# A change to a kernel

A Trainium2 kernel in raw Bass. Each change is traced through the code before it is run; then its result is given, and at the end why.

## The inputs

From the reference program:

~~~python
kernel_name = 'mk_prb_d1_jaxref_r4_d80e76'
~~~

The reference program's inputs, by name, type and shape:

~~~text
L0_attn_x: float32 [8, 1024, 256]
L0_attn_Wq: float32 [256, 512]
L0_attn_Wk: float32 [256, 512]
L0_attn_Wv: float32 [256, 256]
L0_attn_Wo: float32 [256, 256]
L0_attn_lambda_q1: float32 [16]
L0_attn_lambda_k1: float32 [16]
L0_attn_lambda_q2: float32 [16]
L0_attn_lambda_k2: float32 [16]
L0_attn_gamma: float32 [256]
L0_attn_beta: float32 [256]
L0_ffn_q_node_w: float32 [15, 256]
L0_ffn_q_node_b: float32 [15]
L0_ffn_q_w1: float32 [16, 256, 64]
L0_ffn_q_b1: float32 [16, 64]
L0_ffn_q_w2: float32 [16, 64, 256]
L0_ffn_q_b2: float32 [16, 256]
L0_ffn_k_node_w: float32 [15, 256]
L0_ffn_k_node_b: float32 [15]
L0_ffn_k_w1: float32 [16, 256, 64]
L0_ffn_k_b1: float32 [16, 64]
L0_ffn_k_w2: float32 [16, 64, 256]
L0_ffn_k_b2: float32 [16, 256]
L0_ffn_v_node_w: float32 [15, 256]
L0_ffn_v_node_b: float32 [15]
L0_ffn_v_w1: float32 [16, 256, 64]
L0_ffn_v_b1: float32 [16, 64]
L0_ffn_v_w2: float32 [16, 64, 256]
L0_ffn_v_b2: float32 [16, 256]
~~~

## The kernel

This version passes the check below. Parts that the changes do not touch are left out, as marked.

~~~python
import math
from contextlib import ExitStack
import numpy as np
import concourse.bass as bass
from concourse import mybir
F32 = mybir.dt.float32
BF16 = mybir.dt.bfloat16
ALU = mybir.AluOpType
ACT = mybir.ActivationFunctionType
AX = mybir.AxisListType
P = 128
BATCH, SEQ, DIM = 8, 1024, 256
KC = DIM // P
TT = SEQ // P
CH = 512
NCH = SEQ // CH
NFFF, LEAVES, NODES, LEAF_W, DEPTH = 3, 16, 15, 64, 4
HID = LEAVES * LEAF_W
HT = HID // P
BIG = 2.0 ** 100
HEADS, HD = 16, 16
PARTS = 4
SETS = BATCH * HEADS // 2
# ... lines 24 to 26 left out
KS = TERMS * HD
KM = KS + 3 * PARTS
RING = 4
STEPS = NCH * TT
SCALE = HD ** -0.5
LN_EPS = 1e-5
# ... lines 33 to 35 left out
    def __init__(self, base):
        self.base, self.at = base, 0
    def take(self, *shape, dt=F32):
        n = int(np.prod(shape))
        words = (n * (2 if dt == BF16 else 4) + 3) // 4
        words = (words + 7) // 8 * 8
        view = self.base[:, self.at:self.at + words]
        self.at += words
        if dt == BF16:
            view = view.bitcast(BF16)
        view = view[:, 0:n]
        if len(shape) > 1:
            names = "abcde"[:len(shape)]
            sizes = {k: v for k, v in zip(names, shape)}
            view = view.rearrange(f"p ({' '.join(names)}) -> p {' '.join(names)}", **sizes)
        return view
class Chain:
    def __init__(self, eng, sem, start=0):
        self.eng, self.sem, self.n = eng, sem, start
    def __call__(self, ins):
        ins.then_inc(self.sem, 1)
        self.n = self.n + 1
        self.eng.wait_ge(self.sem, self.n)
def rstd_newton(nc, link, out, var, guess, tmp):
    link(nc.vector.reciprocal(out, guess))
    link(nc.vector.tensor_tensor(tmp, out, out, ALU.mult))
    link(nc.vector.tensor_tensor(tmp, tmp, var, ALU.mult))
    link(nc.vector.tensor_scalar(tmp, tmp, -0.5, 1.5, ALU.mult, ALU.add))
    link(nc.vector.tensor_tensor(out, out, tmp, ALU.mult))
def ffn_stage(nc, ctx, base, ps, x, w, scratch):
    ar = Arena(base)
# ... lines 67 to 69 left out
    w1 = ar.take(NFFF, KC, HID)
    w2 = ar.take(NFFF, HT, DIM)
# ... lines 72 to 77 left out
    ident = ar.take(P)
# ... lines 79 to 81 left out
    qk = ar.take(2, KC, SEQ)
    v = ar.take(TT, DIM)
    prob = ar.take(2, SEQ)
    probT = ar.take(2, TT, P)
    ffn_out = ar.take(TT, DIM)
# ... lines 87 to 93 stand in the diff
    var_ready, guess_ready, xn_ready = sem("var_ready"), sem("guess_ready"), sem("xn_ready")
# ... lines 95 to 100 stand in the diff
    LINKS = 5 + 1 + 3 * TT
    assert A_PER % 4 == 0 and V_PER % 4 == 0
    units = [(f, c) for f in range(NFFF) for c in range(NCH)]
# ... lines 104 to 112 left out
    v_att = v_first + len(units) * (HT // 2 + 2)
    def bank_a(k):
        return ps[:, (k % 4) * CH:(k % 4) * CH + CH]
# ... lines 116 to 123 stand in the diff
            nc.sync.dma_start(xs, x[0].rearrange("(t p) d -> p t d", p=P)).then_inc(x_in, 16)
            for dst, name in ((nodeT, "nodeT"), (nodeb[0:NFFF * NODES], "nodeb"), (off_leaf, "off_leaf"),
# ... lines 126 to 133 stand in the diff
                sp.wait_ge(ring_a_used, b * A_PER + 2 + 4)
                sp.wait_ge(ring_v_used, b * V_PER + 2 + 4)
                nc.sync.dma_start(scratch["xnT"][b], xnT).then_inc(xnT_out, 16)
                sp.wait_ge(ffn_stored, b * 16)
                nc.sync.dma_start(ffn_out, x[b].rearrange("(t p) d -> p t d", p=P)).then_inc(sum_in, 16)
                sp.wait_ge(ring_v_used, b * V_PER + V_PER + 4)
                nc.sync.dma_start(scratch["ffn"][b].rearrange("(t p) d -> p t d", p=P), ffn_out).then_inc(ffn_stored, 16)
            sp.wait_ge(x_in, 16 * (BATCH + 1))
            sp.wait_ge(xnT_out, 16 * BATCH)
# ... lines 143 to 149 stand in the diff
                    return bank_a(k)
                def take_v(k):
                    pe.wait_ge(ring_v_used, b * V_PER + k + 1)
                    return bank_v(k)
# ... lines 154 to 163 left out
                for c in range(NCH):
                    bank = take_v(v_bits + c)
                    for k in range(KC):
                        last = nc.tensor.matmul(bank[0:NFFF * NODES, :], nodeT[:, k, :],
                                                xnT[:, k, c * CH:(c + 1) * CH], start=k == 0, stop=k == KC - 1)
                    last.then_inc(ring_v_full, 1)
                for c in range(NCH):
                    pe.wait_ge(ring_v_used, b * V_PER + v_bits + c + 1 + 4)
                    nc.tensor.matmul(take_a(a_sel + c), off_count, bits[:, c * CH:(c + 1) * CH],
# ... lines 173 to 178 stand in the diff
                        bank = (take_v if odd else take_a)(k)
                        cols = slice(c * CH, (c + 1) * CH)
                        nc.tensor.matmul(bank, off_leaf[:, f, t, :], bits[:, cols], start=True, stop=False)
                        for kc in range(KC):
                            last = nc.tensor.matmul(bank, w1[:, f, kc, t * P:(t + 1) * P], xnT[:, kc, cols],
                                                    start=False, stop=kc == KC - 1)
                        last.then_inc(ring_v_full if odd else ring_a_full, 1)
# ... lines 186 to 220 left out
                def turn(t):
                    pe.wait_ge(ring_a_used, b * A_PER + a_att + 2 * t + 2 + 4)
                    for h in range(2):
                        bank = take_v(v_prob(t) + h)
                        for q in range(4):
                            kt = 4 * h + q
                            last = nc.tensor.transpose(bank[:, q * P:(q + 1) * P],
                                                       prob[:, t % 2, kt * P:(kt + 1) * P], ident)
# ... lines 229 to 235 stand in the diff
                    last.then_inc(ring_v_full, 1)
                scores(0)
                for t in range(TT):
# ... lines 239 to 250 stand in the diff
                    return bank_a(k)
                act.wait_ge(xnT_out, b * 16)
                for k in range(KC):
                    nc.scalar.activation(xnT[:, k, CH:SEQ], full(k), ACT.Copy).then_inc(ring_a_used, 1)
                for c in range(NCH):
                    nc.scalar.activation(sel[:, c * CH:(c + 1) * CH], full(a_sel + c), ACT.Relu,
                                         scale=-1.0, bias=1.0).then_inc(ring_a_used, 1)
                for u, (f, c) in enumerate(units):
                    for t in range(0, HT, 2):
                        nc.scalar.activation(hid[:, u % 2, t, :], full(a_hid + u * (HT // 2) + t // 2), ACT.Relu,
                                             bias=b1[:, f * HT + t:f * HT + t + 1]).then_inc(ring_a_used, 1)
                act.wait_ge(var_ready, b + 2)
                nc.scalar.activation(guess, var, ACT.Sqrt).then_inc(guess_ready, 1)
                for t in range(TT):
# ... lines 265 to 274 stand in the diff
            def norm_stats(link, bb):
                dve.wait_ge(x_in, bb * 16 + 16)
                for t in range(TT):
                    ins = nc.vector.bn_stats(stats[:, t, :], xs[:, t, :])
                link(ins)
                nc.vector.memset(tmp, 0.0)
                for t in range(TT):
                    ins = nc.vector.bn_aggr(mv[:, t, :], stats[:, t, :])
                link(ins)
                nc.vector.tensor_scalar(var, mv[:, :, 1], LN_EPS, None, ALU.add).then_inc(var_ready, 1)
            def norm_apply(link, bb):
                dve.wait_ge(guess_ready, bb + 1)
                rstd_newton(nc, link, rstd, var, guess, tmp)
                for t in range(TT):
                    ins = nc.vector.tensor_scalar(xn[:, t, :], xs[:, t, :], mv[:, t, 0:1], rstd[:, t:t + 1],
                                                  ALU.subtract, ALU.mult)
                ins.then_inc(xn_ready, 1)
            link0(nc.vector.memset(bits, 1.0))
            nc.vector.memset(rowsum, 0.0).then_inc(ring_a_used, 4)
            nc.vector.memset(rowmax, 0.0).then_inc(ring_v_used, 4)
# ... lines 295 to 301 stand in the diff
                def full(k):
                    dve.wait_ge(ring_v_full, b * V_PER + k + 1)
                    return bank_v(k)
                dve.wait_ge(xnT_out, b * 16)
                for k in range(KC):
                    nc.vector.tensor_copy(xnT[:, k, 0:CH], full(k)).then_inc(ring_v_used, 1)
# ... lines 308 to 333 left out
                def row_max(t):
                    dve.wait_ge(ring_a_full, b * A_PER + a_att + 2 * t + 2)
                    bk = (a_att + 2 * t) % 4 * CH
# ... lines 337 to 342 stand in the diff
                    if t + 1 < TT:
                        row_max(t + 1)
# ... lines 345 to 356 stand in the diff
    rest = ar.take(2, SEQ)
    xnT = ar.take(KC, SEQ)
    wqk = ar.take(KC, 2, P)
# ... lines 360 to 363 left out
    ident = ar.take(P)
# ... lines 365 to 367 left out
    oset = ar.take(TT, P)
# ... lines 369 to 373 left out
    zeros = ar.take(SEQ, dt=BF16)
    lam_in = ar.take(4, HD)
# ... lines 376 to 383 stand in the diff
    slot_in = [sem(f"slot{s}_in") for s in range(RING)]
    oset_stored = sem("oset_stored")
    lam_dots, lam_exps = sem("lam_dots"), sem("lam_exps")
    aux_full, aux_used = sem("aux_full"), sem("aux_used")
    score_full, exp_done = sem("score_full"), sem("exp_done")
    value_done, value_copied, oturned = sem("value_done"), sem("value_copied"), sem("oturned")
    split_ready, oset_ready = sem("split_ready"), sem("oset_ready")
    mparts_ready, shift_ready = sem("mparts_ready"), sem("shift_ready")
    zeros_ready = sem("zeros_ready")
    dchain, pchain = sem("dchain"), sem("pchain")
    score = ps[:, 0:4 * CH].rearrange("p (a b) -> p a b", a=PARTS)
    value_bank = ps[:, 4 * CH:5 * CH]
    AUX = 3
    aux_bank = [ps[:, (5 + n) * CH:(6 + n) * CH] for n in range(AUX)]
# ... lines 398 to 404 stand in the diff
            out += [("v", n) for n in range(len(V_TILES))]
        if step in (1, 2, 3, 4) and s % 2 == 1 and not tail:
            out.append(("qk", step - 1))
        if step == 2 and not (tail and s == 3):
            out.append(("shift", 0))
        if step == 4 and s > 0:
# ... lines 411 to 416 stand in the diff
            out.append(("o", 2))
        return out
    def uses_before(s, step, kind, number, tail=False):
        count = 0
        for s2 in range(RING):
            for step2 in range(STEPS):
                for one in extras(s2, step2, tail):
                    count += 1
                    if (s2, step2, one) == (s, step, (kind, number)):
                        return count
        return count
    MAXIMA = PARTS * TT * NCH
    PROLOGUE = [("qk", 0, n) for n in range(4)] + [("v", 0, n) for n in range(len(V_TILES))] + [("qk", 1, n) for n in range(4)] + \
        [("max", 0, n) for n in range(MAXIMA)] + [("shift", 0, 0)] + [("max", 1, n) for n in range(MAXIMA)]
    PRO = len(PROLOGUE)
    PER_ITER = uses_before(RING, 0, "", 0)
    LAST_V = len(V_TILES) - 1
    assert PER_ITER % AUX == 0
    with nc.Block() as block:
        @block.sync
        def _(sp):
            nc.sync.dma_start(ident, w["ident"]).then_inc(consts_in, 16)
# ... lines 439 to 444 stand in the diff
                nc.sync.dma_start(xnT, scratch["xnT"][t // 4]).then_inc(tile_in, 16)
                nc.sync.dma_start(wqk, w["wqk"][t % 4]).then_inc(tile_in, 16)
                nc.sync.dma_start(wv, w["wv"][t % 4]).then_inc(tile_in, 16)
            def store_split(t):
                sp.wait_ge(split_ready, t * 4 + 4)
# ... lines 450 to 453 left out
            def load_set(t, half, slot):
                for a, parts in enumerate((TERM_Q, TERM_K)):
                    for i, part in enumerate(parts):
                        src = scratch["split"][t, a, part, 64 * half:64 * half + 64, :]
                        nc.sync.dma_start(ring[HD * i:HD * (i + 1), slot, a],
                                          src.rearrange("(j d) t -> d j t", d=HD)).then_inc(slot_in[slot], 16)
# ... lines 460 to 462 left out
            load_set(0, 1, 1)
            sp.wait_ge(aux_used, PROLOGUE.index(("v", 0, LAST_V)) + 1 + AUX)
# ... lines 465 to 470 stand in the diff
                    if s % 2 == 0:
                        if not (tail and s == 2):
                            load_set(i * 2 + (s // 2 + 1), 1, (s + 3) % RING)
                        if not tail:
                            sp.wait_ge(aux_used, i * PER_ITER + (PRO + AUX + uses_before(s, 1, "v", LAST_V)))
                            load_tile(i * 2 + (s // 2 + 2))
# ... lines 477 to 488 stand in the diff
                pe.wait_ge(aux_used, k + 1)
            def project_qk(t, number, bank):
                a, c = number // 2, number % 2
                pe.wait_ge(tile_in, t * 48 + 48)
                for kc in range(KC):
                    last = nc.tensor.matmul(aux_bank[bank], wqk[:, kc, a, :], xnT[:, kc, c * CH:(c + 1) * CH],
# ... lines 495 to 532 left out
            def values(i, s, step):
                c, kt = step // TT, step % TT
                pe.wait_ge(exp_done, i * SCORES + (2 * (STEPS * s + step) + 2 + 2))
                if kt == 0:
                    pe.wait_ge(value_copied, i * (2 * RING) + (2 * s + c + 2))
                for j in range(PARTS):
                    last = nc.tensor.matmul(value_bank[32 * j:32 * j + 32, :],
# ... lines 540 to 546 stand in the diff
                    project_qk(n, number, k % AUX)
                elif kind == "v":
                    project_v(number, k % AUX)
# ... lines 550 to 555 left out
            def body(i, tail):
                k = 0
                for s in range(RING):
                    for step in range(STEPS):
# ... lines 560 to 562 left out
                        for n, (kind, number) in enumerate(todo + [("", 0)]):
# ... lines 564 to 577 left out
                            if kind == "v":
                                project_v(number, bank)
                            elif kind == "qk":
# ... lines 581 to 586 stand in the diff
                                if number == 0:
                                    pe.wait_ge(slot_in[(s + 2) % RING], i * 192 + 192 * (1 + (s + 2) // RING))
                                row_scores(number, (s + 2) % RING, bank)
# ... lines 590 to 593 left out
        def _(act):
# ... lines 595 to 600 left out
            def body(i):
                for s in range(RING):
                    for step in range(STEPS):
                        g = STEPS * s + step
                        act.wait_ge(value_done, i * (STEPS * RING) + (g + 1))
                        for h in range(2):
                            act.wait_ge(score_full, i * SCORES + (2 * g + h + 1))
                            nc.scalar.activation(prob[:, step % 2, 2 * h:2 * h + 2, :], score[:, 2 * h:2 * h + 2, :],
                                                 ACT.Exp, scale=SCALE).then_inc(exp_done, 1)
                        if step == TT:
# ... lines 611 to 616 stand in the diff
        @block.gpsimd
        def _(pool):
            def split_rest(t, used):
                for number in range(4):
                    a, c = number // 2, number % 2
                    cols = slice(c * CH, (c + 1) * CH)
                    pool.wait_ge(aux_used, used(number))
                    nc.gpsimd.tensor_tensor(split[:, a, 1, cols], rest[:, a, cols], zeros[:, 0:CH], ALU.add
                                            ).then_inc(pchain, 1)
# ... lines 626 to 633 stand in the diff
                last.then_inc(shift_ready, 1)
            pool.wait_ge(zeros_ready, 1)
# ... lines 636 to 638 left out
            def body(i, tail):
                def used(s, step, kind, number):
                    return i * PER_ITER + (PRO + AUX + uses_before(s, step, kind, number, tail))
# ... lines 642 to 651 stand in the diff
        @block.vector
        def _(dve):
            link = Chain(dve, dchain)
            nc.vector.memset(lam[:, 0:1], 0.0).then_inc(aux_used, AUX)
            nc.vector.memset(sign[:, :, 0], 1.0).then_inc(exp_done, 2)
            nc.vector.memset(sign[:, :, 2], 1.0).then_inc(value_done, 2)
# ... lines 658 to 663 stand in the diff
            dve.wait_ge(lam_loaded, 64)
            for n in range(2):
                link(nc.vector.tensor_tensor(lam_prod, lam_in[:, 2 * n], lam_in[:, 2 * n + 1], ALU.mult))
                ins = nc.vector.tensor_reduce(lam_dot[:, n:n + 1], lam_prod, AX.X, ALU.add)
# ... lines 668 to 675 left out
            def full(k):
                dve.wait_ge(aux_full, k + 1)
# ... lines 678 to 701 left out
            def read_shift(n, bank):
                dve.wait_ge(shift_ready, n)
                nc.vector.tensor_copy(mrow[KS:KM, :], aux_bf16[bank][KS:KM, :]).then_inc(aux_used, 1)
            def read_o(link, i, s, c, k, bank):
                src = aux_bank[bank].rearrange("p (q j d) -> p q j d", q=4, j=PARTS)
                link(nc.vector.reciprocal(linv, src[:, :, :, HD]))
                link(nc.vector.tensor_tensor(linv, linv, sign, ALU.mult))
                nc.vector.tensor_tensor(omul, src[:, :, :, 0:HD], linv.unsqueeze(3).to_broadcast([P, 4, PARTS, HD]),
                                        ALU.mult).then_inc(aux_used, 1)
                dve.wait_ge(aux_used, k + 1 + AUX)
                if s == 0 and c == 0:
                    dve.wait_ge(oset_stored, i * 16)
                maps = omul.rearrange("p q (h m) d -> p q h m d", m=2)
                dst = oset[:, 4 * c:4 * c + 4, 32 * s:32 * s + 32].rearrange("p q (h d) -> p q h d", h=2)
                nc.vector.tensor_tensor(dst, maps[:, :, :, 0], maps[:, :, :, 1], ALU.add).then_inc(oset_ready, 1)
            for k, (kind, n, number) in enumerate(PROLOGUE):
                full(k)
                if kind == "qk":
# ... lines 720 to 722 left out
                elif kind == "shift":
                    read_shift(n, k % AUX)
                else:
                    read_max(link, number, k % AUX)
                    if number == MAXIMA - 1:
                        split_max(link, k + 1 + AUX)
# ... lines 729 to 735 stand in the diff
                link = Chain(dve, dchain, i * per_iter + links_before)
                k = 0
                for s in range(RING):
                    for step in range(STEPS):
                        for kind, number in extras(s, step, tail):
                            at = i * PER_ITER + (PRO + k)
# ... lines 742 to 745 left out
                                read_v(number, (s // 2 + 1) % 2, bank)
                            elif kind == "qk":
# ... lines 748 to 754 stand in the diff
                                if number == MAXIMA - 1:
                                    split_max(link, at + 1 + AUX)
# ... lines 757 to 880 stand in the diff
        side = leaf >> depth & 1
        path.append((cur, side))
# ... lines 883 to 895 left out
def build(nc, args):
    with ExitStack() as ctx:
        scratch = {
# ... lines 899 to 911 stand in the diff
    att = {k[len("L0_attn_"):]: v for k, v in a.items() if k.startswith("L0_attn_")}
    ffn = [{k[len("L0_ffn_q_"):]: v for k, v in a.items() if k.startswith(f"L0_ffn_{f}_")} for f in "qkv"]
    def chunks(m):
        return m.reshape(-1, P, m.shape[1]).transpose(1, 0, 2)
# ... lines 916 to 923 left out
    return {
# ... lines 925 to 928 left out
        "lq1": att["lambda_q1"], "lk1": att["lambda_k1"], "lq2": att["lambda_q2"], "lk2": att["lambda_k2"],
        "gamma": att["gamma"], "beta": att["beta"],
# ... lines 931 to 937 stand in the diff
        "off_count": count.astype(bf16),
# ... lines 939 to 946 left out
    arrays, args = {}, {}
    for name, value in laid_out(inputs).items():
        value = np.ascontiguousarray(value)
        arrays[f"in_{name}"] = value
        args[name] = nc.dram_tensor(f"in_{name}", value.shape, mybir.dt.from_np(value.dtype),
                                    kind="ExternalInput").ap()
# ... lines 953 to 956 left out
~~~

## The check

Each version is built for the chip and then run in the instruction-level simulator with its race detector on. The run must end, and the outputs must be finite and agree with the reference within bounds. A version can fail by a data race, a semaphore race, a deadlock, NaN or inf, wrong values, a read of memory that it has not written, or a refusal by the build. The simulator fills memory that was never written with NaN and refuses most reads of bytes that still belong to an earlier tile. The race detector takes semaphore waits and drains, with what follows from them, as order. Queue order serves between TensorE's matmuls and transposes, except in the row-tile case below; on another engine it does not order a compute instruction's write after an earlier compute instruction's read, whatever the distance. It also counts as data races, when nothing orders them, two engines on one PSUM bank and 32-partition quadrant, reads included; two matmuls from different row tiles of one tiling mode into one bank and quadrant; and two Pool instructions in which different Q7 cores both read or both write the same 16 partitions, the cores being counted from each operand's start partition. A wait on an engine's compute instruction covers its earlier compute instructions. Most reads of SBUF or PSUM bytes last written under another tensor's name are refused, padding included.

## Change 1, to the kernel above

~~~diff
--- before.py
+++ after.py
@@ -87,7 +87,7 @@
     stats = ar.take(TT, 6)
     mv = ar.take(TT, 2)
     var, guess, rstd, tmp = ar.take(TT), ar.take(TT), ar.take(TT), ar.take(TT)
-    rowmax, nbias, rowsum, rinv = ar.take(2, 1), ar.take(2, 1), ar.take(2, 1), ar.take(2, 1)
+    rowmax, nbias, rowsum, rinv = ar.take(2, 1), ar.take(2, 1), ar.take(TT, 1), ar.take(2, 1)
     def sem(name):
         return ctx.enter_context(nc.semaphore("f_" + name))
     weights_in, x_in, xnT_out, ffn_stored = sem("weights_in"), sem("x_in"), sem("xnT_out"), sem("ffn_stored")
@@ -95,6 +95,7 @@
     ring_a_full, ring_a_used = sem("ring_a_full"), sem("ring_a_used")
     ring_v_full, ring_v_used = sem("ring_v_full"), sem("ring_v_used")
     sum_in = sem("sum_in")
+    w_in = [sem(f"w{f}_in") for f in range(NFFF)]
     nbias_ready, dchain = sem("nbias_ready"), sem("dchain")
     A_PER = 2 + 2 + NFFF * NCH * HT // 2 + 2 * TT
     V_PER = 2 + 2 + NFFF * NCH * (HT // 2 + 2) + 3 * TT
@@ -116,8 +117,10 @@
     def bank_v(k):
         return ps[:, (4 + k % 4) * CH:(4 + k % 4) * CH + CH]
     def v_prob(t):
-        return v_att + 3 * t
-    N_W = 10
+        return v_att + 2 * t + max(t - 1, 0)
+    def v_value(t):
+        return v_prob(t + 1) + 2 if t < TT - 1 else v_value(t - 1) + 1
+    N_SMALL = 7
     with nc.Block() as block:
         @block.sync
         def _(sp):
@@ -126,8 +129,8 @@
                               (off_count, "off_count"), (ident, "ident"), (b1, "b1"), (b2, "b2")):
                 nc.sync.dma_start(dst, w[name]).then_inc(weights_in, 16)
             for f in range(NFFF):
-                nc.sync.dma_start(w1[:, f], w["w1"][f]).then_inc(weights_in, 16)
-            nc.sync.dma_start(w2, w["w2"]).then_inc(weights_in, 16)
+                nc.sync.dma_start(w1[:, f], w["w1"][f]).then_inc(w_in[f], 16)
+                nc.sync.dma_start(w2[:, f], w["w2"][f]).then_inc(w_in[f], 16)
             with sp.Fori(0, BATCH) as b:
                 sp.wait_ge(xn_ready, b + 1)
                 nc.sync.dma_start(xs, x[(b + 1) % BATCH].rearrange("(t p) d -> p t d", p=P)).then_inc(x_in, 16)
@@ -143,7 +146,7 @@
             sp.wait_ge(ffn_stored, 16 * BATCH)
         @block.tensor
         def _(pe):
-            pe.wait_ge(weights_in, 16 * (N_W + 1))
+            pe.wait_ge(weights_in, 16 * N_SMALL)
             with pe.Fori(0, BATCH) as b:
                 def take_a(k):
                     pe.wait_ge(ring_a_used, b * A_PER + k + 1)
@@ -173,6 +176,7 @@
                                      start=True, stop=True).then_inc(ring_a_full, 1)
                 def hidden(u):
                     f, c = units[u]
+                    pe.wait_ge(w_in[f], 32)
                     for t in range(HT):
                         odd = t % 2
                         k = t // 2 + (v_hid(u) if odd else a_hid + u * (HT // 2))
@@ -229,7 +233,7 @@
                         last.then_inc(ring_v_full, 1)
                 def values(t):
                     pe.wait_ge(ring_v_used, b * V_PER + v_prob(t) + 2 + 4)
-                    bank = take_v(v_prob(t) + 2)
+                    bank = take_v(v_value(t))
                     for kt in range(TT):
                         last = nc.tensor.matmul(bank[:, 0:DIM], probT[:, t % 2, kt, :], v[:, kt, :],
                                                 start=kt == 0, stop=kt == TT - 1)
@@ -239,12 +243,14 @@
                     if t + 1 < TT:
                         scores(t + 1)
                     turn(t)
-                    values(t)
+                    if t > 0:
+                        values(t - 1)
+                values(TT - 1)
         @block.scalar
         def _(act):
             act.wait_ge(var_ready, 1)
             nc.scalar.activation(guess, var, ACT.Sqrt).then_inc(guess_ready, 1)
-            act.wait_ge(weights_in, 16 * (N_W + 1))
+            act.wait_ge(weights_in, 16 * N_SMALL)
             with act.Fori(0, BATCH) as b:
                 def full(k):
                     act.wait_ge(ring_a_full, b * A_PER + k + 1)
@@ -265,10 +271,10 @@
                     full(a_att + 2 * t + 1)
                     act.wait_ge(nbias_ready, b * TT + t + 1)
                     if t >= 2:
-                        act.wait_ge(ring_v_used, b * V_PER + v_prob(t - 2) + 3 + 4)
+                        act.wait_ge(ring_v_used, b * V_PER + v_prob(t - 2) + 2 + 4)
                     bk = (a_att + 2 * t) % 4 * CH
                     nc.scalar.activation(prob[:, t % 2, :], ps[:, bk:bk + SEQ], ACT.Exp, scale=FFN_SCALE,
-                                         bias=nbias[:, t % 2], accum_out=rowsum[:, t % 2]).then_inc(ring_a_used, 2)
+                                         bias=nbias[:, t % 2], accum_out=rowsum[:, t]).then_inc(ring_a_used, 2)
         @block.vector
         def _(dve):
             link0 = Chain(dve, dchain)
@@ -295,7 +301,7 @@
             norm_stats(link0, 0)
             norm_apply(link0, 0)
             n0 = link0.n
-            dve.wait_ge(weights_in, 16 * (N_W + 1))
+            dve.wait_ge(weights_in, 16 * N_SMALL)
             per_batch = 2 + 5 + TT * 2
             with dve.Fori(0, BATCH) as b:
                 link = Chain(dve, dchain, b * per_batch + n0)
@@ -337,6 +343,10 @@
                     link(nc.vector.tensor_reduce(rowmax[:, t % 2], ps[:, bk:bk + SEQ], AX.X, ALU.max))
                     nc.vector.tensor_scalar(nbias[:, t % 2], rowmax[:, t % 2], -FFN_SCALE, None, ALU.mult
                                             ).then_inc(nbias_ready, 1)
+                def value(t):
+                    link(nc.vector.reciprocal(rinv[:, t % 2], rowsum[:, t]))
+                    nc.vector.scalar_tensor_tensor(ffn_out[:, t, :], full(v_value(t))[:, 0:DIM], rinv[:, t % 2],
+                                                   ffn_out[:, t, :], ALU.mult, ALU.add).then_inc(ring_v_used, 1)
                 row_max(0)
                 dve.wait_ge(sum_in, b * 16 + 16)
                 for t in range(TT):
@@ -345,12 +355,12 @@
                     for h in range(2):
                         nc.vector.tensor_copy(probT[:, t % 2, 4 * h:4 * h + 4, :].rearrange("p a b -> p (a b)"),
                                               full(v_prob(t) + h)).then_inc(ring_v_used, 1)
-                    link(nc.vector.reciprocal(rinv[:, t % 2], rowsum[:, t % 2]))
-                    nc.vector.scalar_tensor_tensor(ffn_out[:, t, :], full(v_prob(t) + 2)[:, 0:DIM], rinv[:, t % 2],
-                                                   ffn_out[:, t, :], ALU.mult, ALU.add).then_inc(ring_v_used, 1)
+                    if t > 0:
+                        value(t - 1)
                     if t == 3:
                         norm_apply(link, b + 1)
-def attention_stage(nc, ctx, base, ps, w, scratch):
+                value(TT - 1)
+def attention_stage(nc, ctx, base, ps, w, scratch, out):
     ar = Arena(base)
     ring = ar.take(RING, 2, PARTS, SEQ, dt=BF16)
     split = ar.take(2, 3, SEQ, dt=BF16)
@@ -376,8 +386,11 @@
     lam_prod = ar.take(HD)
     lam_dot, lam_exp, lam = ar.take(2), ar.take(2), ar.take(1)
     sign = ar.take(4, PARTS)
+    proj = OutputGroup(nc, ctx, ar, "a_")
     def sem(name):
         return ctx.enter_context(nc.semaphore("a_" + name))
+    o_zeroed, o_zero_stored, group_in, group_out = (
+        sem("o_zeroed"), sem("o_zero_stored"), sem("group_in"), sem("group_out"))
     consts_in, lam_loaded = sem("consts_in"), sem("lam_loaded")
     tile_in = sem("tile_in")
     split_stored = sem("split_stored")
@@ -398,7 +411,7 @@
     aux_bf16 = [a.bitcast(BF16) for a in aux_bank]
     ITERS = SETS // RING
     SCORES = 2 * STEPS * RING
-    V_TILES = ((0, 3), (3, 6), (6, 8))
+    V_TILES = ((0, TT),)
     def extras(s, step, tail):
         out = []
         if step == 1 and s % 2 == 0 and not (tail and s == 2):
@@ -411,6 +424,8 @@
             out.append(("o", 1))
         if step == 11:
             out.append(("o", 0))
+        if s == 2 and step in (5, 6, 8, 9):
+            out.append(("turn" if step < 8 else "out", step % 5 if step < 8 else step - 8))
         if not (tail and s >= 2):
             out += [("max", 4 * step + n) for n in range(4)]
         if s == RING - 1 and step == STEPS - 1:
@@ -439,6 +454,7 @@
             nc.sync.dma_start(identb, w["identb"]).then_inc(consts_in, 16)
             for s in range(RING):
                 nc.sync.dma_start(ring[KS:KM, s, 1], w["pick"]).then_inc(consts_in, 16)
+            proj.load_consts(nc.sync, w, consts_in)
             for n, name in enumerate(("lq1", "lk1", "lq2", "lk2")):
                 nc.sync.dma_start(lam_in[:, n], w[name].partition_broadcast(P)).then_inc(lam_loaded, 16)
             def load_tile(t):
@@ -465,6 +481,10 @@
             load_tile(1)
             store_split(1)
             load_set(1, 0, 2)
+            sp.wait_ge(o_zeroed, 1)
+            for n in range(2):
+                nc.sync.dma_start(scratch["o"][n].rearrange("t p d -> p t d"), oset).then_inc(o_zero_stored, 16)
+            sp.wait_ge(o_zero_stored, 32)
             def body(i, tail):
                 for s in range(RING):
                     sp.wait_ge(score_full, i * SCORES + 2 * STEPS * s)
@@ -477,12 +497,21 @@
                     elif not tail:
                         store_split(i * 2 + (s // 2 + 2))
                         load_set(i * 2 + (s // 2 + 2), 0, (s + 3) % RING)
+                    if s == 1:
+                        sp.wait_ge(proj.y_ready, i * 1)
+                        sp.wait_ge(oset_stored, i * 16)
+                        group = (i + (2 * BATCH - 2)) % (2 * BATCH)
+                        proj.load(nc.sync, scratch, i // 2 * 2, group // 2, group % 2, group_in)
+                sp.wait_ge(proj.y_ready, i + 1)
+                group = (i + (2 * BATCH - 2)) % (2 * BATCH)
+                proj.store(nc.sync, out, group // 2, group % 2, group_out)
                 sp.wait_ge(oset_ready, i * (2 * RING) + (2 * RING + 2))
-                nc.sync.dma_start(scratch["o"][i].rearrange("t p d -> p t d"), oset).then_inc(oset_stored, 16)
+                nc.sync.dma_start(scratch["o"][i + 2].rearrange("t p d -> p t d"), oset).then_inc(oset_stored, 16)
             with sp.Fori(0, ITERS - 1) as i:
                 body(i, False)
             body(ITERS - 1, True)
             sp.wait_ge(oset_stored, 16 * ITERS)
+            sp.wait_ge(group_out, 16 * ITERS)
         @block.tensor
         def _(pe):
             def aux(k):
@@ -540,7 +569,7 @@
                                             vaug[:, s // 2, kt, 2 * (s % 2) + j // 2, :], prob[:, step % 2, j, :],
                                             start=kt == 0, stop=kt == TT - 1, tile_position=(0, 32 * j))
                 last.then_inc(value_done, 1)
-            pe.wait_ge(consts_in, 16 * (2 + RING))
+            pe.wait_ge(consts_in, 16 * (2 + RING + 3))
             for k, (kind, n, number) in enumerate(PROLOGUE):
                 aux(k)
                 if kind == "qk":
@@ -581,6 +610,12 @@
                                 project_qk(i * 2 + (s // 2 + 2), number, bank)
                             elif kind == "shift":
                                 turn_shift(i * RING + (s + 1), bank)
+                            elif kind == "turn":
+                                if number == 0:
+                                    pe.wait_ge(group_in, i * 48 + 48)
+                                proj.turn(nc, aux_bank[bank], number, ident).then_inc(aux_full, 1)
+                            elif kind == "out":
+                                proj.project(nc, aux_bank[bank], number).then_inc(aux_full, 1)
                             elif kind == "o":
                                 turn_o(0 if number == 0 else 1, i * RING + (s - 1 if number == 1 else s), bank)
                             else:
@@ -611,6 +646,9 @@
                             copy_values(i, s, 0)
                         if step == 0 and s > 0:
                             copy_values(i, s - 1, 1)
+                        if s == 2 and step == STEPS - 3:
+                            act.wait_ge(proj.var_ready, i + 1)
+                            proj.guess_std(nc)
                 copy_values(i, RING - 1, 1)
             with act.Fori(0, ITERS) as i:
                 body(i)
@@ -626,8 +664,10 @@
                     pool.wait_ge(pchain, t * 4 + (number + 1))
                     nc.gpsimd.tensor_tensor(split[:, a, 2, cols], rest[:, a, cols], split[:, a, 1, cols],
                                             ALU.subtract).then_inc(split_ready, 1)
-            def place_shift(slot, used, splits):
+            def place_shift(slot, used, splits, groups=None):
                 pool.wait_ge(split_ready, splits)
+                if groups is not None:
+                    pool.wait_ge(proj.y_ready, groups)
                 pool.wait_ge(aux_used, used)
                 for j in range(PARTS):
                     last = nc.gpsimd.tensor_tensor(ring[KS:KM, slot, 0, j, :], mrow[KS:KM, :], zeros[KS:KM, :], ALU.add)
@@ -642,10 +682,12 @@
                 for s in range(RING):
                     if not (tail and s == RING - 1):
                         place_shift((s + 1) % RING, used(s, 2, "shift", 0),
-                                    ITERS * 8 if tail else i * 8 + (8 + s // 2 * 4))
+                                    ITERS * 8 if tail else i * 8 + (8 + s // 2 * 4), i * 1)
                     if s % 2 == 1 and not tail:
                         pool.wait_ge(shift_ready, i * RING + (s + 2))
                         split_rest(i * 2 + (s // 2 + 2), lambda number: used(s, 1 + number, "qk", number))
+                pool.wait_ge(group_in, i * 48 + 48)
+                proj.finish_pool(nc, pool, i)
             with pool.Fori(0, ITERS - 1) as i:
                 body(i, False)
             body(ITERS - 1, True)
@@ -658,6 +700,7 @@
             nc.vector.memset(linv, 0.0).then_inc(value_copied, 2)
             nc.vector.memset(omul, 0.0).then_inc(oset_ready, 2)
             nc.vector.memset(zeros, 0.0).then_inc(zeros_ready, 1)
+            nc.vector.memset(oset, 0.0).then_inc(o_zeroed, 1)
             link(nc.vector.memset(vaug, 0.0))
             nc.vector.memset(vaug[:, 0, :, :, HD:HD + 1], 1.0)
             link(nc.vector.memset(vaug[:, 1, :, :, HD:HD + 1], 1.0))
@@ -729,7 +772,7 @@
             links_before = link.n
             def links_in(tail):
                 kinds = [e for s in range(RING) for step in range(STEPS) for e in extras(s, step, tail)]
-                return sum({"qk": 1, "o": 2}.get(kind, 0) for kind, _ in kinds) + \
+                return sum({"qk": 1, "o": 2}.get(kind, 0) for kind, _ in kinds) + OutputGroup.LINKS + \
                     4 * sum(e == ("max", MAXIMA - 1) for e in kinds)
             per_iter = links_in(False)
             def body(i, tail):
@@ -748,7 +791,18 @@
                                 read_qk(link, i * 2 + (s // 2 + 2), number, bank)
                             elif kind == "shift":
                                 read_shift(i * RING + (s + 1), bank)
+                            elif kind == "turn":
+                                proj.read_turned(nc, aux_bank[bank], number).then_inc(aux_used, 1)
+                            elif kind == "out":
+                                if number == 0:
+                                    dve.wait_ge(group_out, i * 16)
+                                proj.read_projected(nc, aux_bank[bank], number).then_inc(aux_used, 1)
+                                if number == 1:
+                                    dve.wait_ge(aux_used, at + 1 + AUX)
+                                    proj.stats(nc, link)
                             elif kind == "o":
+                                if (s, step) == (3, 11):
+                                    proj.normalise(nc, dve, link, i)
                                 read_o(link, i, s - 1 if number == 1 else s, 0 if number == 0 else 1, at, bank)
                             else:
                                 read_max(link, number, bank)
@@ -757,124 +811,142 @@
             with dve.Fori(0, ITERS - 1) as i:
                 body(i, False)
             body(ITERS - 1, True)
-def output_stage(nc, ctx, base, ps, w, scratch, out):
+class OutputGroup:
+    G = 4
+    LINKS = 2 + 5
+    def __init__(self, nc, ctx, ar, prefix):
+        G = self.G
+        self.o_in = ar.take(2, G, P)
+        self.sum_in = ar.take(G, DIM)
+        self.oT = ar.take(G, KC, P)
+        self.y = ar.take(G, DIM)
+        self.wo = ar.take(KC, DIM)
+        self.gamma = ar.take(DIM)
+        self.beta = ar.take(DIM)
+        self.bn = ar.take(G, 6)
+        self.mv = ar.take(G, 2)
+        self.var, self.guess, self.rstd, self.tmp = ar.take(G), ar.take(G), ar.take(G), ar.take(G)
+        def sem(name):
+            return ctx.enter_context(nc.semaphore(prefix + name))
+        self.var_ready, self.guess_ready = sem("var_ready"), sem("guess_ready")
+        self.normal_ready, self.pchain, self.y_ready = sem("normal_ready"), sem("group_pchain"), sem("y_ready")
+    def load_consts(self, sp, w, done):
+        sp.dma_start(self.wo, w["wo"]).then_inc(done, 16)
+        sp.dma_start(self.gamma, w["gamma"].partition_broadcast(P)).then_inc(done, 16)
+        sp.dma_start(self.beta, w["beta"].partition_broadcast(P)).then_inc(done, 16)
+    def tokens(self, a, b, h):
+        return a[b].rearrange("(g t p) d -> g p t d", p=P, t=self.G)[h]
+    def load(self, sp, scratch, slot, b, h, done):
+        for half in range(2):
+            src = scratch["o"][slot + half].rearrange("(g t) p d -> g p t d", t=self.G)[h]
+            sp.dma_start(self.o_in[:, half], src).then_inc(done, 16)
+        sp.dma_start(self.sum_in, self.tokens(scratch["ffn"], b, h)).then_inc(done, 16)
+    def store(self, sp, out, b, h, done):
+        sp.dma_start(self.tokens(out, b, h), self.y).then_inc(done, 16)
+    def turn(self, nc, bank, n, ident):
+        for q in range(2):
+            for kc in range(KC):
+                at = (q * KC + kc) * P
+                last = nc.tensor.transpose(bank[:, at:at + P], self.o_in[:, kc, 2 * n + q], ident)
+        return last
+    def project(self, nc, bank, n):
+        for q in range(2):
+            for kc in range(KC):
+                last = nc.tensor.matmul(bank[:, q * DIM:(q + 1) * DIM], self.oT[:, 2 * n + q, kc], self.wo[:, kc],
+                                        start=kc == 0, stop=kc == KC - 1)
+        return last
+    def read_turned(self, nc, bank, n):
+        return nc.vector.tensor_copy(self.oT[:, 2 * n:2 * n + 2].rearrange("p a b c -> p (a b c)"), bank)
+    def read_projected(self, nc, bank, n):
+        return nc.vector.tensor_copy(self.y[:, 2 * n:2 * n + 2].rearrange("p a b -> p (a b)"), bank)
+    def stats(self, nc, link):
+        for q in range(self.G):
+            ins = nc.vector.bn_stats(self.bn[:, q], self.y[:, q])
+        link(ins)
+        nc.vector.memset(self.tmp, 0.0)
+        for q in range(self.G):
+            ins = nc.vector.bn_aggr(self.mv[:, q], self.bn[:, q])
+        link(ins)
+        nc.vector.tensor_scalar(self.var, self.mv[:, :, 1], LN_EPS, None, ALU.add).then_inc(self.var_ready, 1)
+    def normalise(self, nc, dve, link, n):
+        dve.wait_ge(self.guess_ready, n + 1)
+        rstd_newton(nc, link, self.rstd, self.var, self.guess, self.tmp)
+        for q in range(self.G):
+            ins = nc.vector.tensor_scalar(self.y[:, q], self.y[:, q], self.mv[:, q, 0:1], self.rstd[:, q:q + 1],
+                                          ALU.subtract, ALU.mult)
+        ins.then_inc(self.normal_ready, 1)
+    def guess_std(self, nc):
+        nc.scalar.activation(self.guess, self.var, ACT.Sqrt).then_inc(self.guess_ready, 1)
+    def finish_pool(self, nc, pool, n):
+        pool.wait_ge(self.normal_ready, n + 1)
+        wide = [P, self.G, DIM]
+        nc.gpsimd.tensor_tensor(self.y, self.y, self.gamma.unsqueeze(1).to_broadcast(wide), ALU.mult
+                                ).then_inc(self.pchain, 1)
+        pool.wait_ge(self.pchain, n * 2 + 1)
+        nc.gpsimd.tensor_tensor(self.y, self.y, self.beta.unsqueeze(1).to_broadcast(wide), ALU.add
+                                ).then_inc(self.pchain, 1)
+        pool.wait_ge(self.pchain, n * 2 + 2)
+        nc.gpsimd.tensor_tensor(self.y, self.y, self.sum_in, ALU.add).then_inc(self.y_ready, 1)
+def last_groups_stage(nc, ctx, base, ps, w, scratch, out):
     ar = Arena(base)
-    G = 4
-    o_in = ar.take(2, 2, G, P)
-    f_in = ar.take(2, G, DIM)
-    oT = ar.take(2, G, KC, P)
-    y = ar.take(2, G, DIM)
-    wo = ar.take(KC, DIM)
-    gamma = ar.take(DIM)
-    beta = ar.take(DIM)
     ident = ar.take(P)
-    stats = ar.take(G, 6)
-    mv = ar.take(G, 2)
-    var, guess, rstd, tmp = ar.take(G), ar.take(G), ar.take(G), ar.take(G)
+    groups = [OutputGroup(nc, ctx, ar, f"o{h}_") for h in range(2)]
     def sem(name):
         return ctx.enter_context(nc.semaphore("o_" + name))
-    consts_in = sem("consts_in")
+    consts_in, stored, dchain = sem("consts_in"), sem("stored"), sem("dchain")
     group_in = [sem(f"group{h}_in") for h in range(2)]
-    stored = [sem(f"stored{h}") for h in range(2)]
-    turned, turned_copied, projected = sem("turned"), sem("turned_copied"), sem("projected")
-    var_ready, guess_ready, rest_ready, y_ready = sem("var_ready"), sem("guess_ready"), sem("rest_ready"), sem("y_ready")
-    dchain = sem("dchain")
-    def turn_bank(h, n):
+    turned, turned_read, projected, projected_read = (
+        sem("turned"), sem("turned_read"), sem("projected"), sem("projected_read"))
+    def bank(h, n):
         return ps[:, (4 * h + n) * CH:(4 * h + n + 1) * CH]
-    def out_tile(h, q):
-        at = (4 * h + 2) * CH + q * DIM
-        return ps[:, at:at + DIM]
-    def tokens(a, b, h):
-        return a[b, h * G * P:(h + 1) * G * P, :].rearrange("(t p) d -> p t d", p=P)
     with nc.Block() as block:
         @block.sync
         def _(sp):
-            nc.sync.dma_start(wo, w["wo"]).then_inc(consts_in, 16)
             nc.sync.dma_start(ident, w["ident"]).then_inc(consts_in, 16)
-            nc.sync.dma_start(gamma, w["gamma"].partition_broadcast(P)).then_inc(consts_in, 16)
-            nc.sync.dma_start(beta, w["beta"].partition_broadcast(P)).then_inc(consts_in, 16)
-            def load(b, h):
-                for half in range(2):
-                    src = scratch["o"][b * 2 + half, G * h:G * h + G]
-                    nc.sync.dma_start(o_in[:, h, half], src.rearrange("t p d -> p t d")).then_inc(group_in[h], 16)
-                nc.sync.dma_start(f_in[:, h], tokens(scratch["ffn"], b, h)).then_inc(group_in[h], 16)
-            load(0, 0)
-            load(0, 1)
-            with sp.Fori(0, BATCH) as b:
-                for h in range(2):
-                    sp.wait_ge(y_ready, b * 2 + (h + 1))
-                    nc.sync.dma_start(tokens(out, b, h), y[:, h]).then_inc(stored[h], 16)
-                    load((b + 1) % BATCH, h)
-            for h in range(2):
-                sp.wait_ge(stored[h], 16 * BATCH)
-                sp.wait_ge(group_in[h], 48 * (BATCH + 1))
+            for h, g in enumerate(groups):
+                g.load(nc.sync, scratch, 2 * BATCH, BATCH - 1, h, group_in[h])
+                g.load_consts(nc.sync, w, consts_in)
+            for h, g in enumerate(groups):
+                sp.wait_ge(g.y_ready, 1)
+                g.store(nc.sync, out, BATCH - 1, h, stored)
+            sp.wait_ge(stored, 32)
         @block.tensor
         def _(pe):
-            pe.wait_ge(consts_in, 64)
-            with pe.Fori(0, BATCH) as b:
-                for h in range(2):
-                    pe.wait_ge(group_in[h], b * 48 + 48)
-                    for n in range(2):
-                        for q2 in range(2):
-                            for kc in range(KC):
-                                at = (q2 * KC + kc) * P
-                                last = nc.tensor.transpose(turn_bank(h, n)[:, at:at + P],
-                                                           o_in[:, h, kc, 2 * n + q2], ident)
-                        last.then_inc(turned, 1)
-                    pe.wait_ge(y_ready, b * 2 + h)
-                    for q in range(G):
-                        if q % 2 == 0:
-                            pe.wait_ge(turned_copied, b * 4 + (2 * h + q // 2 + 1))
-                        for kc in range(KC):
-                            last = nc.tensor.matmul(out_tile(h, q), oT[:, h, q, kc], wo[:, kc], start=kc == 0,
-                                                    stop=kc == KC - 1)
-                        if q % 2 == 1:
-                            last.then_inc(projected, 1)
+            pe.wait_ge(consts_in, 16 * 7)
+            for h, g in enumerate(groups):
+                pe.wait_ge(group_in[h], 48)
+                for n in range(2):
+                    g.turn(nc, bank(h, n), n, ident).then_inc(turned, 1)
+            for h, g in enumerate(groups):
+                for n in range(2):
+                    pe.wait_ge(turned_read, 2 * h + n + 1)
+                    g.project(nc, bank(h, 2 + n), n).then_inc(projected, 1)
         @block.scalar
         def _(act):
-            with act.Fori(0, BATCH) as b:
-                for h in range(2):
-                    for n in range(2):
-                        act.wait_ge(turned, b * 4 + (2 * h + n + 1))
-                        nc.scalar.activation(oT[:, h, 2 * n:2 * n + 2], turn_bank(h, n), ACT.Copy
-                                             ).then_inc(turned_copied, 1)
-                    act.wait_ge(var_ready, b * 2 + (h + 1))
-                    nc.scalar.activation(guess, var, ACT.Sqrt).then_inc(guess_ready, 1)
+            for h, g in enumerate(groups):
+                act.wait_ge(g.var_ready, 1)
+                g.guess_std(nc)
         @block.gpsimd
         def _(pool):
-            pool.wait_ge(consts_in, 64)
-            with pool.Fori(0, BATCH) as b:
-                for h in range(2):
-                    pool.wait_ge(group_in[h], b * 48 + 48)
-                    nc.gpsimd.tensor_tensor(f_in[:, h], f_in[:, h], beta.unsqueeze(1).to_broadcast([P, G, DIM]),
-                                            ALU.add).then_inc(rest_ready, 1)
+            pool.wait_ge(consts_in, 16 * 7)
+            for h, g in enumerate(groups):
+                pool.wait_ge(group_in[h], 48)
+                g.finish_pool(nc, pool, 0)
         @block.vector
         def _(dve):
-            dve.wait_ge(consts_in, 64)
-            per_batch = 2 * (2 + 5 + 2)
-            with dve.Fori(0, BATCH) as b:
-                link = Chain(dve, dchain, b * per_batch)
-                for h in range(2):
-                    for q in range(G):
-                        dve.wait_ge(projected, b * 4 + (2 * h + q // 2 + 1))
-                        ins = nc.vector.bn_stats(stats[:, q], out_tile(h, q))
-                    link(ins)
-                    nc.vector.memset(tmp, 0.0)
-                    for q in range(G):
-                        ins = nc.vector.bn_aggr(mv[:, q], stats[:, q])
-                    link(ins)
-                    nc.vector.tensor_scalar(var, mv[:, :, 1], LN_EPS, None, ALU.add).then_inc(var_ready, 1)
-                    dve.wait_ge(guess_ready, b * 2 + (h + 1))
-                    rstd_newton(nc, link, rstd, var, guess, tmp)
-                    dve.wait_ge(stored[h], b * 16)
-                    for q in range(G):
-                        ins = nc.vector.tensor_scalar(y[:, h, q], out_tile(h, q), mv[:, q, 0:1], rstd[:, q:q + 1],
-                                                      ALU.subtract, ALU.mult)
-                    link(ins)
-                    link(nc.vector.tensor_tensor(y[:, h], y[:, h], gamma.unsqueeze(1).to_broadcast([P, G, DIM]),
-                                                 ALU.mult))
-                    dve.wait_ge(rest_ready, b * 2 + (h + 1))
-                    nc.vector.tensor_tensor(y[:, h], y[:, h], f_in[:, h], ALU.add).then_inc(y_ready, 1)
+            link = Chain(dve, dchain)
+            for h, g in enumerate(groups):
+                for n in range(2):
+                    dve.wait_ge(turned, 2 * h + n + 1)
+                    g.read_turned(nc, bank(h, n), n).then_inc(turned_read, 1)
+            for h, g in enumerate(groups):
+                for n in range(2):
+                    dve.wait_ge(projected, 2 * h + n + 1)
+                    g.read_projected(nc, bank(h, 2 + n), n).then_inc(projected_read, 1)
+                dve.wait_ge(projected_read, 2 * h + 2)
+                g.stats(nc, link)
+            for g in groups:
+                g.normalise(nc, dve, link, 0)
 def leaf_path(leaf):
     cur, path = 0, []
     for depth in range(DEPTH - 1, -1, -1):
@@ -899,13 +971,13 @@
             "xnT": nc.dram_tensor("scratch_xnT", [BATCH, P, KC, SEQ], F32, kind="Internal").ap(),
             "ffn": nc.dram_tensor("scratch_ffn", [BATCH, SEQ, DIM], F32, kind="Internal").ap(),
             "split": nc.dram_tensor("scratch_split", [SETS // 2, 2, 3, P, SEQ], BF16, kind="Internal").ap(),
-            "o": nc.dram_tensor("scratch_o", [SETS // RING, TT, P, P], F32, kind="Internal").ap(),
+            "o": nc.dram_tensor("scratch_o", [SETS // RING + 2, TT, P, P], F32, kind="Internal").ap(),
         }
         base = ctx.enter_context(nc.sbuf_tensor("arena", [P, 52800], F32))
         ps = ctx.enter_context(nc.psum_tensor("psum", [P, 8 * CH], F32))
         ffn_stage(nc, ctx, base, ps, args["x"], args, scratch)
-        attention_stage(nc, ctx, base, ps, args, scratch)
-        output_stage(nc, ctx, base, ps, args, scratch, args["out"])
+        attention_stage(nc, ctx, base, ps, args, scratch, args["out"])
+        last_groups_stage(nc, ctx, base, ps, args, scratch, args["out"])
 def laid_out(inputs):
     bf16 = mybir.dt.np(BF16)
     a = {k: np.asarray(v) for k, v in inputs.items()}
@@ -931,7 +1003,7 @@
         "nodeT": chunks(np.concatenate([p["node_w"].T for p in ffn], 1)),
         "nodeb": np.concatenate([p["node_b"] for p in ffn])[:, None],
         "w1": np.stack([chunks(p["w1"].transpose(1, 0, 2).reshape(DIM, HID)) for p in ffn]),
-        "w2": np.stack([chunks(p["w2"].reshape(HID, DIM)) for p in ffn], 1),
+        "w2": np.stack([chunks(p["w2"].reshape(HID, DIM)) for p in ffn]),
         "b1": np.concatenate([p["b1"].reshape(HT, P).T for p in ffn], 1),
         "b2": b2,
         "off_leaf": unit.astype(bf16),
~~~

### Trace

1. The hunks in order.
   - FFN `rowsum` goes from 2 to TT slots. New `w_in[f]` semaphores; `v_prob`/`v_value` renumber the V ring; `N_SMALL = 7`.
   - w1 and w2 load per f. PE runs `values(t-1)` after `turn(t)`. ACT's prob wait and `accum_out` change; DVE gets `value(t)`.
   - Attention: `proj = OutputGroup`, and semaphores `o_zeroed`, `o_zero_stored`, `group_in`, `group_out`. `V_TILES` becomes one entry. `extras` gains turn/out at s=2, steps 5, 6, 8, 9.
   - SP: zero stores of `oset` into scratch o[0], o[1], then a group load at s=1 and a group store per iteration. The o slot is `i + 2`.
   - PE, ACT, Pool and DVE get the group's work, and DVE memsets `oset`.
   - `output_stage` is replaced by `last_groups_stage`. Scratch o has 18 slots; w2's host layout changes.

2. FFN weights. The small loads are nodeT, nodeb, off_leaf, off_count, ident, b1, b2: seven, and 7+3+1 equals the old `N_W + 1`. Each `w_in[f]` gets 16+16 and `hidden(u)` waits for 32, the full count. Second-layer reads of w2 follow `hidden` of the same f. Closed.

3. V ring numbering, relative to `v_att`: prob(0)=0,1; prob(1)=2,3; value(0)=4; prob(2)=5,6; value(1)=7; prob(7)=20,21; value(6)=22; value(7)=23. That is 24 = 3*TT uses, each once. PE order is turn0, turn1, values0, turn2, values1, ..., turn7, values6, values7, which matches. DVE consumes in the same order.

4. Can the delayed values see overwritten `probT`? The copies for t wait for `full(v_prob(t)+h)`, a PE increment issued after values(t-2), and matmuls complete in order. `prob[t%2]` is rewritten after both copies of t-2, by the count `v_prob(t-2) + 2 + 4`. `rowsum[:, t]` is read after copies(t), whose turn waited for exp t through `ring_a_used`. Closed.

5. Is `rinv[:, 1]` at value(7) written while the STT of value(5) reads it? Use 19 is value(5), and full(22) covers only uses up to 18. The `link` after value(6)'s reciprocal, however, waits on a later DVE instruction, and that covers the earlier STT. Closed. Links per batch remain 2+5+2*TT.

6. Group indices. ITERS = 64/4 = 16. Iteration i stores o[i+2]. Group (i+14)%16 gives 14, 15, 0, ..., 13. At i=2, slot 2 with half 0/1 reads o[2], o[3], written by iterations 0 and 1; `oset_stored >= 32` covers both. At i=15, slot 14 reads o[14], o[15] for batch 6, half 1. Iterations 0 and 1 read zeros and write a provisional batch 7, which the last stage rewrites from slots 16, 17 after `group_out`. LN of a zero row has var = 1e-5, so it is finite.

7. Aux counts. PROLOGUE is now 4+1+4+64+1+64 = 138. PER_ITER loses 2 V uses at each of two steps and gains 4, so it is unchanged modulo 3. One V tile of 8 tiles, at what appears to be 64 columns each, is 512 columns, one bank; `project_v` is left out.

8. `oset`. DVE does `nc.vector.memset(oset, 0.0).then_inc(o_zeroed, 1)`. SP waits for it, issues two DMAs that read `oset`, and alone waits for `o_zero_stored, 32`. What stops DVE's first real write of `oset` before those reads end? In `read_o` the guard is `dve.wait_ge(oset_stored, i * 16)`, which at i=0 is a wait for 0.

9. An indirect path would need something SP issues after its wait. After it come load_set(1,1,3), incrementing `slot_in[3]`, and load_tile(2). PE waits for slot (s+2)%4: slot 2 at s=0, loaded by `load_set(1, 0, 2)` before the zero stores; slot 3 only at s=1. Tile 2 serves qk at s=1. The V projection at s=0 fills half (0+1)%2, tile 1, loaded earlier. The first `read_o` is ("o", 0) at s=0, step 11, and it writes `oset[:, 0:4, 0:32]`. No printed wait orders it after the DMA reads. The hidden lines are unchanged ones and cannot name the new semaphore. This is a write after read between a DMA and VectorE, unordered; in time the DMA is probably long finished, but a race detector judges by waits.

10. `oT`. `project` reads what `read_turned` wrote, with no wait of its own except `pe.wait_ge(aux_used, k + 1)`, which covers uses up to k-3. In an ordinary iteration step 6 has turn 1 and four maxima and step 7 four more, so out 0 at step 8 is far enough away. In the tail, `if not (tail and s >= 2)` drops the maxima at s=2. The printed uses are then turn0=k, turn1=k+1, out0=k+2, and the wait covers only up to k-1. DVE's copy of turn0 is uncovered. For out1=k+3 the wait covers turn0 only, while it reads turn1's `oT[:, 2:4]`. The exp and value waits concern ACT, not DVE. This is a second missing order.

11. Rest of the group. `y` is rewritten after `group_out >= i*16`; `stats` runs after `aux_used, at + 1 + AUX`; Pool's three passes chain through `pchain`; `sum_in` and `o_in` reload after `y_ready >= i`. LINKS = 2+5 matches stats plus Newton. PE's constants count 2+RING+3 matches the three new loads. In the last stage, `projected_read` 2h+2 guards `stats`, and the constants wait for 7*16: ident plus 2*3. Closed.

12. Weighing. No cyclic wait, bad count or illegal operand appears. Two unordered pairs remain: the zero-store DMA read of `oset` against DVE's write in iteration 0, met first and present on any schedule as missing order, and `oT` in the tail. The forecast is a data race, most likely reported on `oset`.

Verdict before the run: it fails with a data race (chance of passing: 7 in 100).

### Result

The version failed with a data race.

~~~text
RaceCondition: Single-core race (core 0)
WRITE(arena) without proper synchronization with prior op READ(arena) that updates a_o_zero_stored to 32, but this WRITE only waited on a_o_zero_stored >= 0. The prior op is SDMA packets on HWDGE queue of SP (qSPDynamicHW) engines 0,1,2,3,4,5,6,7,8,9,10,11,12,13,14,15 (#106 on engine 0).
Prior Instruction I-1740 :  SP DMACopy out=[dt.float32@scratch_o_set+131072:[[128, 128], [16384, 8], [1, 128]]] in=[dt.float32@arena_set+31824:[[52800, 128], [128, 8], [1, 128]]] queue=qSPDynamicHW mode=Copy oob_is_err=True cce_op=AluOpType.bypass single_packet=False ant_dge_precooked=True  update:S[a_o_zero_stored]+=16
Current Instruction I-7345 : DVE TensorTensor wait:S[a_oset_stored]>=R[DVE_tmp_7342] out=[dt.float32@arena_set+31824:[[52800, 128], [128, 4], [1, 32]]] in=[dt.float32@arena_set+31552:[[52800, 128], [32, 8], [1, 16]], dt.float32@arena_set+31568:[[52800, 128], [32, 8], [1, 16]]] op=AluOpType.add  update:S[a_oset_ready]++1
~~~

## Trying a fix

Steps 8 and 9 found this: I-1740 is the zero store reading `oset`, I-7345 the add in `read_o`, which waited on `a_o_zero_stored` >= 0 instead of 32. DVE must wait before that write. Step 10's `oT` gap in the tail needs its own PE wait.

~~~diff
--- before.py
+++ after.py
@@ -616,4 +616,6 @@
                                 proj.turn(nc, aux_bank[bank], number, ident).then_inc(aux_full, 1)
                             elif kind == "out":
+                                pe.wait_ge(aux_used, i * PER_ITER + (
+                                    PRO + AUX + uses_before(s, 5 + number, "turn", number, tail)))
                                 proj.project(nc, aux_bank[bank], number).then_inc(aux_full, 1)
                             elif kind == "o":
@@ -754,4 +756,5 @@
                 dve.wait_ge(aux_used, k + 1 + AUX)
                 if s == 0 and c == 0:
+                    dve.wait_ge(o_zero_stored, 32)
                     dve.wait_ge(oset_stored, i * 16)
                 maps = omul.rearrange("p q (h m) d -> p q h m d", m=2)
~~~

The full count 32 puts both zero stores before the first write of `oset`. The second wait counts DVE's read of the matching turn, at step 5 or 6, before `project` reads `oT`. DVE needs neither later PE work for that read nor later SP work for the zero stores, so no cyclic wait shows. Left-out waits before the zero stores and a further hidden race remain the risk; passing is likelier than not. Chance of passing: 77 in 100.

The patched version passed the check.

The run confirms that both waits build and end without deadlock, and that no other fault stopped the check; the patched version was not run on a chip. The wait for 32 cures the `oset` race and gives up only overlap between the zero stores and the first write. The `aux_used` wait closes the tail's `oT` gap by the code, but no run tested either hunk alone or reported `oT`. No other place to mend shows.

## Why change 1 failed

The rule, from the message and the check: an engine's write after an SP DMA's read of the same bytes needs a wait that covers the end of that DMA, for example on its semaphore or on something ordered after another engine's wait for it. The Trainium skill's DMA page likewise gives the full completion count as the ordering available. Before the change nothing read `oset` ahead of the loop, so a wait for 0 was enough.

For `oT` the rule is that a matmul's read needs a wait that covers VectorE's write; the bank wait covers uses only up to three back.

On a chip the order is missing too, but by the code only the zero copies could be spoiled through the `oset` pair. They feed the provisional batch 7, which `last_groups_stage` rewrites after `group_out`. The final output would stay right as far as that pair goes (not run).

The trace in hindsight. Steps 8 and 9 decided it, and they hold. Step 6 already held the fact that makes the `oset` race harmless to the final output: iterations 0 and 1 write a batch that is rewritten.

The results do not settle step 10, the tail's `oT` read, since no message named it. The patched version adds a wait on `aux_used` for the matching turn before `proj.project`, so it does not have that fault. Steps 7 and 10 leaned partly on left-out lines, `project_v` and the PE loop.

To carry over. When a change adds an SP DMA that reads a buffer before a loop, check that the engine which first overwrites the buffer has a wait that covers the end of that DMA, for example on its semaphore or through another engine that has waited on it. Here SP had waited for 32, but no printed wait of DVE before its first write follows from that. A loop guard of the form `i * 16` is a wait for 0 on the first trip.
